# A change to a kernel

A Trainium2 kernel in raw Bass. Each change is traced through the code before it is run; then its result is given, and at the end why.

## The inputs

The reference program's inputs, by name, type and shape:

~~~text
x: float32 [2, 1024, 256]
ctx_1024: float32 [2, 154, 256]
fside_Bx16xSxS2_0: float32 [2, 16, 1024, 154]
mask_Bx16xSxS2_bk1: bool [2, 16, 1024, 154]
L0_attn_W_to: float32 [128, 256]
L0_attn_log_decay: float32 [64]
L0_attn_frequencies: float32 [64]
L0_attn_W_from: float32 [256, 128]
L0_attn_ln1_g: float32 [256]
L0_attn_ln1_b: float32 [256]
L0_attn_ln3_g: float32 [256]
L0_attn_ln3_b: float32 [256]
L0_attn_W_ffn1: float32 [1024, 256]
L0_attn_b_ffn1: float32 [1024]
L0_attn_W_ffn2: float32 [256, 1024]
L0_attn_b_ffn2: float32 [256]
L0_xattn_Wq: float32 [256, 256]
L0_xattn_bq: float32 [256]
L0_xattn_Wk: float32 [256, 256]
L0_xattn_bk: float32 [256]
L0_xattn_Wv: float32 [256, 256]
L0_xattn_bv: float32 [256]
L0_xattn_Wo: float32 [256, 256]
L0_xattn_bo: float32 [256]
L0_ffn_w1: float32 [1024, 256]
L0_ffn_conv_w: float32 [1024, 1, 3]
L0_ffn_conv_b: float32 [1024]
L0_ffn_w2: float32 [256, 1024]
L1_attn_Q: float32 [64, 256, 16]
L1_attn_K: float32 [64, 256, 16]
L1_attn_V: float32 [64, 256, 16]
L1_attn_W: float32 [256, 64, 16]
L1_xattn_q_weights: float32 [256, 16, 64]
L1_xattn_k_weights: float32 [256, 16, 64]
L1_xattn_v_weights: float32 [256, 16, 64]
L1_xattn_g_weights: float32 [256, 16, 64]
L1_xattn_g_bias: float32 [16, 64]
L1_xattn_o_weights: float32 [16, 64, 256]
L1_xattn_o_bias: float32 [256]
L1_ffn_w_gate: float32 [768, 256]
L1_ffn_w_up: float32 [768, 256]
L1_ffn_w_down: float32 [256, 768]
~~~

## The kernel

This version passes the check below. Parts that the changes do not touch are left out, as marked.

~~~python
from contextlib import ExitStack
import numpy as np
import concourse.bass as bass
from concourse import mybir
F32 = mybir.dt.float32
F32R = mybir.dt.float32r
BF16 = mybir.dt.bfloat16
U8 = mybir.dt.uint8
I16 = mybir.dt.int16
U16 = mybir.dt.uint16
ALU = mybir.AluOpType
ACT = mybir.ActivationFunctionType
AX = mybir.AxisListType
P = 128
B, S, D = 2, 1024, 256
N = B * S
NT = N // P
BT = S // P
# ... lines 19 to 21 left out
H = 16
HP = H // 2
# ... lines 24 to 31 left out
LANES = 4
WIDE = 2
class Signals:
    def __init__(self, nc, ctx):
        self.nc, self.ctx, self.made = nc, ctx, {}
    def __call__(self, name):
        if name not in self.made:
            self.made[name] = self.ctx.enter_context(self.nc.semaphore(name.replace(".", "_")))
        return self.made[name]
class Waiter:
    def __init__(self, eng, signal):
        self.eng, self.sem, self.met = eng, signal, {}
    def wait_ge(self, name, value):
        if value > self.met.get(name, 0):
            self.met[name] = value
            self.eng.wait_ge(self.sem(name), value)
# ... lines 48 to 50 left out
    def add(self, *steps):
        for step in steps:
            kind = step[0]
            self.count[kind] = self.count.get(kind, 0) + 1
            self.number[step] = self.count[kind]
            self.steps.append(step)
# ... lines 57 to 60 left out
def together(*chains):
    chains = [iter(c) for c in chains]
    while chains:
        for c in list(chains):
# ... lines 65 to 84 left out
def lane_of(L, T):
    return {0: T % LANES, 1: T // BT, 2: T // BT, 3: 2 + T // BT, 4: T % WIDE, 5: OUTPUTS.index(T) % LANES if T < BT else T % LANES, 6: 0, 7: T % LANES}[L]
def turn_room(k, L, T):
    if ("turn", L, T) in k.room:
        return k.room["turn", L, T]
# ... lines 90 to 92 left out
def norm_chain(L, T):
    if L:
        yield ("r", L, T)
    yield ("stats", L, T)
    yield ("aggr", L, T)
    yield ("unit", L, T)
    if L != 7:
        yield ("turn", L, T)
        yield ("put", L, T)
    if L == 7:
        yield ("store", T)
# ... lines 104 to 106 left out
def taken(k, L, T):
    return ("ln.act", k.ln_act["sum", L, T]) if aside(L, T) else ("ln.r", k.order.at("r", L, T))
def norm_vector(e, w, k):
    sem, at = k.sem, k.order.at
# ... lines 111 to 132 left out
    sem, at = k.sem, k.order.at
# ... lines 134 to 148 left out
    sem, at = k.sem, k.order.at
# ... lines 150 to 164 left out
def norm_scalar(e, w, k):
    sem, at = k.sem, k.order.at
    def total(L, T):
        lane, b, t = lane_of(L, T), T // BT, T % BT
        if L == 0:
            w.wait_ge("load.ffn", 64)
            e.activation(k.r4[:, lane, :], k.xt(T), ACT.Identity, accum_out=k.lst[:, lane, 0:1]).then_inc(sem("ln.act"), 1)
# ... lines 172 to 182 left out
        e.activation(k.r4[:, lane, :], ps, ACT.Identity, scale=1.0 if L == 3 else 0.1, accum_out=k.lst[:, lane, 0:1]).then_inc(sem("ln.act"), 1)
    def mean(L, T):
        s, n = k.lst[:, lane_of(L, T), :], k.ln_act["sum", L, T]
        w.wait_ge("ln.act", n)
        e.mul(s[:, 1:2], s[:, 0:1], -1.0 / D).then_inc(sem("ln.act"), 1)
    def square(L, T):
# ... lines 189 to 191 left out
        e.activation(k.ljunk[:, :], k.r4[:, lane, :], ACT.Square, bias=k.lst[:, lane, 1:2], accum_out=k.lst[:, lane, 2:3]).then_inc(sem("ln.act"), 1)
# ... lines 193 to 196 left out
    def side(L, T):
# ... lines 198 to 202 left out
        e.activation(dst, k.r4[:, lane, :], ACT.Identity, scale=k.rstd[:, lane, 1:2], bias=k.lst[:, lane, 3:4]).then_inc(sem("ln.side"), 1)
    def put(L, T):
# ... lines 205 to 208 left out
        if L in (0, 1):
            g = 4 * L
            for c in range(DC):
                m = e.activation(k.XT[:, c, T * P:(T + 1) * P], k.PS[:, bank, half + c * P:half + (c + 1) * P], ACT.Identity,
                                 scale=k.lnc[:, g + c:g + c + 1], bias=k.lnc[:, g + 2 + c:g + 3 + c])
        else:
            m = e.copy(k.XT[:, :, T * P:(T + 1) * P], k.PS[:, bank, half:half + D].rearrange("p (c q) -> p c q", c=DC))
        m.then_inc(sem("ln.put"), 1)
    return {"sum": total, "mean": mean, "square": square, "shift": shift, "side": side, "put": put}
def flips_tensor(e, w, k):
    sem = k.sem
    def flip(n):
        kind, srcs, dst, bank, by = k.flips[n]
# ... lines 222 to 247 left out
        if ("flip", n) in k.room:
            w.wait_ge(*k.room["flip", n][1:])
# ... lines 250 to 254 left out
        for q, x in enumerate(srcs):
# ... lines 256 to 258 left out
def flip_space(k, n):
    kind, srcs, dst, bank, by = k.flips[n]
    bank = k.room.get(("flip", n), (bank,))[0]
    return k.PS[:, bank, :] if srcs[0].dtype == F32 else k.PS[:, bank, :].bitcast(BF16), srcs[0].shape[0], srcs[0].shape[1]
def flip_source(k, n):
    kind, srcs, dst, bank, by = k.flips[n]
# ... lines 265 to 267 left out
def flips_scalar(e, w, k):
    sem, at = k.sem, k.order.at
    def flip(n):
# ... lines 271 to 276 left out
        else:
            e.copy(dst, src).then_inc(sem("flip.scalar"), 1)
    return {"flip": flip}
def flips_vector(e, w, k):
    sem, at = k.sem, k.order.at
# ... lines 282 to 288 left out
def opening_tiles(k, sb, sc):
# ... lines 290 to 304 left out
    k.ct = sb("ct", [P, B, D], scope=sc)
# ... lines 306 to 313 left out
def opening_order(k):
# ... lines 315 to 318 left out
    ahead, behind = [[(kind, 0, T0 + lane) for lane in range(LANES)] for T0 in (0, BT) for kind in ("stats",)]
    o.add(*ahead, *[("aggr", 0, T) for *_, T in ahead])
    for (*_, T), (*_, U) in zip(ahead, behind):
        o.add(("unit", 0, T), ("stats", 0, U), ("aggr", 0, U), ("turn", 0, T), ("put", 0, T))
    for *_, U in behind:
# ... lines 324 to 326 left out
def opening_sync(e, w, k):
    sem, a = k.sem, k.a
    def open_():
# ... lines 330 to 339 left out
        e.dma_start(k.ct[0:KT, :, :], a["ctx_1024"][:, P:S2, :].rearrange("b k d -> k b d")).then_inc(sem("load.context"), 16)
# ... lines 341 to 347 left out
        for n, name in enumerate(("bq", "bk")):
# ... lines 349 to 351 left out
def opening_scalar(e, w, k):
    sem, a = k.sem, k.a
    def open_():
        for n, name in enumerate(("ln1_g", "ln1_b", "ln3_g", "ln3_b")):
            e.dma_start(k.lnc[:, 2 * n:2 * n + 2], a["L0_attn_" + name].rearrange("(c p) -> p c", p=P)).then_inc(sem("load.x"), 16)
        for b in range(B):
            for n, name in enumerate(("log_decay", "frequencies")):
# ... lines 359 to 376 left out
    sem = k.sem
# ... lines 378 to 420 left out
    sem = k.sem
# ... lines 422 to 440 left out
    sem, at = k.sem, k.order.at
# ... lines 442 to 452 left out
def recurrence_order(k):
# ... lines 454 to 458 left out
    for n, j in enumerate(range(0, 8, 2)):
        k.flip_of("ffn", [k.w2[:, c, q * P:(q + 1) * P] for q in (j, j + 1) for c in range(2)],
                  k.W2T[:, j:j + 2, :].rearrange("p q d -> p (q d)"), n % 2 * 2, "scalar")
    first = list(range(2, len(k.flips)))
    for b in range(B):
        k.flip_of("context", [k.cm[:, b, c * P:(c + 1) * P] for c in range(DC)], k.ctxT[:, :, b * S2:b * S2 + P], 6 + b, "scalar")
    second = list(range(first[-1] + 1, len(k.flips)))
# ... lines 466 to 472 left out
    k.x0flipped = sum(by == "scalar" for *_, by in k.flips)
# ... lines 474 to 478 left out
    for n, j in enumerate(range(0, EC, 2)):
        k.flip_of("w2i", [v[:, c, q * P:(q + 1) * P] for q in (j, j + 1) for c in range(DC)],
                  k.w2i[:, j:j + 2, :].rearrange("p q d -> p (q d)"), 6 + n % 2, "scalar")
    third = list(range(second[-1] + 1, len(k.flips)))
    k.flipped = sum(by == "scalar" for *_, by in k.flips)
    o.add(("rec_in", 0), ("rec_in", 1))
    for T0 in (BT // 2, BT + BT // 2):
        o.add(*together(*[[(kind, 0, T0 + lane) for kind in ("sum", "mean", "square", "root", "shift", "side", "turn", "put")] for lane in range(LANES)]))
# ... lines 487 to 504 left out
    for n, T in enumerate(k.near_tiles):
        needs["n.query", T] = [("put", 2, T)] + ([("sum" if aside(3, k.near_tiles[n - 2]) else "r", 3, k.near_tiles[n - 2])] if n > 1 else [])
        needs["n.mix", T] = [("n.turned", T)]
        needs["sum" if aside(3, T) else "r", 3, T] = [("n.out", T)]
# ... lines 509 to 511 left out
    for c in range(1, BT + 1):
        net = Chain(o, needs, network_chain(c - 1))
        other = Chain(o, needs, first_chunk(third, x0) if c == 1 else ())
        for n in range(2 * C if c < BT else 0):
            o.add((("scan", "clip")[n % 2], c * C + n // 2))
            for chain in (net, scores, sums, ends, other):
                chain.offer(0.5)
# ... lines 519 to 528 left out
    while any(chain.step for chain in chains.values()):
        for chain in chains.values():
            chain.offer(100)
def first_chunk(third, x0):
# ... lines 533 to 535 left out
    for b in range(B):
        for i in range(5):
            yield GAPS["piece"] if b + i == 0 else 0.5, ("n.piece", b, i)
# ... lines 539 to 543 left out
GAPS = dict(value=26.5, piece=33.5, f0=3.5, f0l=8, sum1=14, shift1=6.5, turn1=4.5, up0=4.5, up=5.5, down0=6.5, down1=2, sum2=8.5, sum2l=17, shift2=6, turn2=16.5,
            turn2l=5, score=11, score1=2, top=18, top3=0.5, peak=7, mix=23, spread=11.5, normal=16.5, inv=0, back=0, out=3, sum3=18, shift3=33, r3=4.5)
class Chain:
# ... lines 547 to 551 left out
    def offer(self, passed):
        close = 1 if passed >= 100 else 0
        while self.step and all(s in self.o.number for s in self.needs.get(self.step, ())):
            self.left -= passed
            passed = 0
# ... lines 557 to 564 left out
def network_chain(t):
    pair = [b * BT + t for b in range(B)]
    late = t >= BT - 2
    def norm(L, gap, root, turn):
        beside = (("sum", gap), ("mean", 0), ("square", 0), ("root", 0), ("shift", root), ("side", 0), ("turn", turn))
        alone = (("r", gap), ("stats", 0), ("aggr", 0), ("unit", 0), ("turn", 0))
        for kind, wait in (*(beside if aside(L, t) else alone), ("put", 0)):
            for i, T in enumerate(pair):
# ... lines 573 to 583 left out
    sem, at = k.sem, k.order.at
# ... lines 585 to 622 left out
def recurrence_tensor(e, w, k):
    sem, at = k.sem, k.order.at
# ... lines 625 to 627 left out
    def tails():
        w.wait_ge("load.context", 32)
        for b in range(B):
            for c in range(DC):
                m = e.transpose(k.PS[:, 5, (b * DC + c) * 32:(b * DC + c) * 32 + KT], k.ct[0:KT, b, c * P:(c + 1) * P], k.ident[0:KT, 0:KT])
# ... lines 633 to 664 left out
def recurrence_scalar(e, w, k):
    sem, at = k.sem, k.order.at
    def absolute():
        w.wait_ge("load.ternary", 32)
        e.activation(k.wj[:, :], k.wr[0][:, :], ACT.Abs, accum_out=k.wsc[:, 0:1]).then_inc(sem("tern.scalar"), 1)
        w.wait_ge("tern.scalar", 1)
        e.activation(k.wj[:, :], k.wr[1][:, :], ACT.Abs, accum_out=k.wsc[:, 1:2]).then_inc(sem("tern.scalar"), 1)
    def tails():
        w.wait_ge("aside", 2)
        for b in range(B):
            m = e.copy(k.ctxT[:, :, b * S2 + P:(b + 1) * S2], k.PS[:, 5, b * 64:b * 64 + 64].rearrange("p (c q) -> p c q", c=DC)[:, :, 0:KT])
# ... lines 676 to 679 left out
    def tern_round():
        w.wait_ge("tern.factor", 2)
        for n in range(2):
            e.activation(k.wr[n][:, :], k.wr[n][:, :], ACT.Identity, scale=k.wsc[:, 4 + n:5 + n], bias=k.magic[:, 0:1]).then_inc(sem("tern.scalar"), 1)
    def tern_int():
        for n in range(2):
            w.wait_ge("tern.scalar", n + 3)
            e.activation(k.wi[n][:, :], k.wr[n][:, :], ACT.Identity, bias=k.magic[:, 1:2]).then_inc(sem("tern.scalar"), 1)
    def up(t, j):
# ... lines 689 to 691 left out
        e.activation(k.hT[:, j, :, :].rearrange("p b q -> p (b q)"), k.PS[:, j % 2, 0:B * P], ACT.Gelu, bias=k.b1c[:, j:j + 1]).then_inc(sem("net.gelu"), 1)
    def rec_out(c):
# ... lines 694 to 696 left out
        for b in range(B):
            for part in range(2):
                src = k.sq[b * F:(b + 1) * F, c % 2, 1, :].rearrange("p (t j) -> p t j", j=6)
                y = e.copy(k.zs[part * F:(part + 1) * F, b, :], src[:, 1:C + 1, 1 + 3 * part])
        y.then_inc(sem("rec.out"), 1)
    def rec_in(c):
# ... lines 703 to 707 left out
        e.copy(second[:, 0:C, 2], k.vr[:, c * C:(c + 1) * C])
        e.copy(second[:, 0:C, 5], k.vi[:, c * C:(c + 1) * C]).then_inc(sem("rec.in"), 1)
    return {"absolute": absolute, "tails": tails, "tern_round": tern_round, "tern_int": tern_int, "up": up, "rec_in": rec_in, "rec_out": rec_out}
def recurrence_pool(e, w, k):
    sem, at = k.sem, k.order.at
# ... lines 713 to 742 left out
def near_scores(T):
# ... lines 744 to 752 left out
    yield 0, ("n.turned", T)
# ... lines 754 to 761 left out
def near_ends(T):
    g = GAPS
    if aside(3, T):
        for kind, wait in (("sum", g["sum3"]), ("mean", 0), ("square", 0), ("root", 0), ("shift", g["shift3"]), ("side", 0)):
            yield wait, (kind, 3, T)
    else:
        for kind, wait in (("r", g["r3"]), ("stats", 0), ("aggr", 0), ("unit", 0)):
            yield wait, (kind, 3, T)
def near_tensor(e, w, k):
    sem, at, PS = k.sem, k.order.at, k.PS
# ... lines 772 to 794 left out
    def score(T, part):
# ... lines 796 to 800 left out
        w.wait_ge("n.exp", 5 * (n - 1) - 1)
# ... lines 802 to 814 left out
    def turned(T):
        n, b = at("n.query", T), T // BT
        w.wait_ge("n.q", 2 * n)
        for m in range(4):
            for j in range(4):
                y = e.matmul(PS[:, 4 + j, m * P:(m + 1) * P], k.nkT[32 * j:32 * j + 32, m, b, 0:P], k.nqT[32 * j:32 * j + 32, n % 2, m, :],
                             start=True, stop=True, skip_group_check=True)
        y.then_inc(sem("n.turned"), 1)
        for m in range(4):
            for j in range(4):
                y = e.matmul(PS[32 * j:32 * j + 32, 2 + n % 2, m * P:(m + 1) * P], k.nkT[32 * j:32 * j + 32, m, b, P:P + 32], k.nqT[32 * j:32 * j + 32, n % 2, m, :],
                             start=True, stop=True, skip_group_check=True)
        y.then_inc(sem("n.turned"), 1)
    def mix(T):
        n, b = at("n.query", T), T // BT
        w.wait_ge("n.exp", 5 * n)
# ... lines 831 to 860 left out
    return {"n.key": key, "n.value": value, "n.query": query, "n.score": score, "n.peak": peak, "n.turned": turned, "n.mix": mix, "n.spread": spread, "n.back": back, "n.out": out}
def near_scalar(e, w, k):
    sem, at, PS = k.sem, k.order.at, k.PS
    def key(m):
        w.wait_ge("n.key", m + 1)
        w.wait_ge("x0.ones", 1)
        e.activation(k.nkT[:, m, :, 0:S2], PS[:, m, 0:B * S2].rearrange("p (b s) -> p b s", b=B), ACT.Identity, bias=k.x0col[:, 4 + m:5 + m]).then_inc(sem("n.k"), 1)
    def queries(n):
        for m in range(4):
            y = e.activation(k.nqT[:, n % 2, m, :], PS[:, 2 + n % 2, m * P:(m + 1) * P], ACT.Identity, bias=k.x0qs[:, m:m + 1])
        y.then_inc(sem("n.q"), 1)
    def query(T):
        n = at("n.query", T)
        w.wait_ge("n.query", n)
        w.wait_ge("n.turned", 2 * (n - 2))
# ... lines 876 to 881 left out
    def turned(T):
        n = at("n.query", T)
        w.wait_ge("n.mix", n - 1)
        w.wait_ge("n.turned", 2 * n - 1)
        for j in range(4):
            e.activation(k.nPT[:, j, :], PS[:, 4 + j, :], ACT.Exp).then_inc(sem("n.exp"), 1)
        w.wait_ge("n.turned", 2 * n)
        e.activation(k.nPt[:, :], PS[:, 2 + n % 2, :], ACT.Exp).then_inc(sem("n.exp"), 1)
    def mix(T):
# ... lines 891 to 893 left out
        e.copy(k.nyS[:, :, :].rearrange("p m q -> p (m q)"), PS[:, 2 + n % 2, :]).then_inc(sem("n.yS"), 1)
    def back(T):
# ... lines 896 to 898 left out
        e.copy(k.nyT[:, :, :].rearrange("p c q -> p (c q)"), PS[:, 2 + n % 2, 0:D]).then_inc(sem("n.yT"), 1)
    return {"n.key": key, "n.query": query, "n.peak": peak, "n.turned": turned, "n.mix": mix, "n.back": back}
def near_vector(e, w, k):
    sem, at, PS = k.sem, k.order.at, k.PS
    def piece(b, i):
# ... lines 904 to 936 left out
    return {"n.piece": piece, "n.top": top, "n.inverse": inverse, "n.normal": normal, "r3": r}
# ... lines 938 to 961 left out
def ternary_begin():
    yield 0, ("taps", 0)
    yield 1, ("t1.steps", 0)
    for kind in ("t1.scale", "t1.round"):
        for T in range(4):
# ... lines 967 to 969 left out
def ternary_order(k):
# ... lines 971 to 993 left out
    for u in range(blocks):
# ... lines 995 to 999 left out
        for i, T in enumerate(range(4 * u, 4 * u + 4)):
            m = across + 3 + u % 2 - u // 3 + i
            put(m, ("t2.scale", T), ("t2.round", T))
# ... lines 1003 to 1006 left out
    for u in range(1, blocks):
        n = EC * (u - 1)
        put(n, ("t1.steps", u))
        for i, T in enumerate(range(4 * u, 4 * u + 4)):
            put(n + 1 + i, ("t1.scale", T))
# ... lines 1012 to 1019 left out
    for kind, m in (("cq", 8), ("ck", 11), ("cv", 13)):
# ... lines 1021 to 1024 left out
    k.room["cq", 0, 0] = (7, "t2.silu", o.at("t2.silu", 3, EC - 1))
    k.room["ck", 0, 0] = (7, "c.q", 1)
    k.room["cv", 0, 0] = (7, "c.k", 1)
    k.first = {kind: sum(k.flips[x[1]][4] == "scalar" for x in o.steps if x[0] == "flip" and x[1] < n0 + 4 * i + 4) for i, kind in enumerate(("cq", "ck", "cv"))}
# ... lines 1029 to 1031 left out
    for T in range(NT):
        k.room["turn", 4, T] = (6, "ln.put", o.at("put", 4, T) - 1)
def ternary_vector(e, w, k):
    sem, at, PS = k.sem, k.order.at, k.PS
# ... lines 1036 to 1047 left out
        for T in range(4 * u, 4 * u + 4):
# ... lines 1049 to 1053 left out
    def round1(T):
        w.wait_ge("t1.scale", T + 1)
# ... lines 1056 to 1086 left out
    def scale2(T):
# ... lines 1088 to 1090 left out
        e.tensor_tensor(k.hm_[:, T % 2, :, :], k.hs[:, u % 2, q * P:(q + 1) * P, :], bass.AP(k.rsb, q * P, [[512, P], [1, P], [0, EC]]), ALU.mult).then_inc(sem("t2.scale"), 1)
    def round2(T):
        w.wait_ge("t2.scale", T + 1)
# ... lines 1094 to 1098 left out
    return {"t1.steps": steps1, "t1.round": round1, "t2.diagonals": diagonals, "t2.conv": conv, "t2.max": most, "t2.steps": steps2, "t2.diag": diag, "t2.scale": scale2, "t2.round": round2, "r4": r}
# ... lines 1100 to 1102 left out
    sem, at, PS = k.sem, k.order.at, k.PS
# ... lines 1104 to 1152 left out
def ternary_scalar(e, w, k):
    sem, at, a, PS = k.sem, k.order.at, k.a, k.PS
# ... lines 1155 to 1160 left out
    def scale1(T):
# ... lines 1162 to 1164 left out
            w.wait_ge("t1.turn", at("t1.turn", u - 1, T % 4 // 2))
        e.activation(k.xs4[:, T % 4, :], k.xt(T), ACT.Identity, scale=k.s1[:, u % 2, 2, T % 4:T % 4 + 1], bias=k.magic[:, 0:1]).then_inc(sem("t1.scale"), 1)
    def turn1(u, hf):
        w.wait_ge("t1.turn", at("t1.turn", u, hf))
        if u >= 2:
            w.wait_ge("t1.mm", EC * (u - 1))
        e.copy(k.tqT[:, u % 2, :, hf * 256:(hf + 1) * 256], PS[:, 2 if u else 1, :].rearrange("p (c q) -> p c q", c=DC)).then_inc(sem("t1.xqT"), 1)
    def mm1(u, j):
        n = EC * u + j + 1
        w.wait_ge("load.ternary", 64)
        w.wait_ge("t1.mm", n)
        e.copy(tap(k, u, j, 1), PS[:, n % 2, :]).then_inc(sem("t1.hb"), 1)
        if by_tensor(j):
            return
        v = vector_chunk(u, j)
        if v >= RING:
            w.wait_ge("t2.silu", at("t2.silu", *chunk_of(v - RING)))
        e.activation(k.cv[:, v % RING, :], PS[:, n % 2, :], ACT.Identity, scale=k.cw[:, j, 1:2], bias=k.cw[:, j, 3:4]).then_inc(sem("t1.tap"), 1)
    def silu(u, j):
        dst = k.hs[:, u % 2, :, j]
        if u >= 2:
            w.wait_ge("t2.scale", 4 * (u - 1))
        if by_tensor(j):
            w.wait_ge("t2.conv", k.conv_pe.index((u, j)) + 1)
            e.activation(dst, PS[:, 7, :], ACT.Silu, bias=k.cw[:, j, 3:4]).then_inc(sem("t2.silu"), 1)
        else:
            v = vector_chunk(u, j)
            w.wait_ge("t2.taps", 2 * k.conv_dve.index((u, j)) + 2)
            e.activation(dst, k.cv[:, v % RING, :], ACT.Silu).then_inc(sem("t2.silu"), 1)
    def spread(u):
        w.wait_ge("t2.spread", u + 1)
        w.wait_ge("t2.scale", 4 * u)
        e.copy(k.rsb[:, :], PS[:, 3, :]).then_inc(sem("t2.rsb"), 1)
    return {"taps": taps, "t1.scale": scale1, "t1.turn": turn1, "t1.mm": mm1, "t2.silu": silu, "t2.spread": spread}
def ternary_pool(e, w, k):
    sem = k.sem
    def taps(b):
        w.wait_ge("net.down", 2 * BT)
        if b:
            w.wait_ge("n.mix", NT)
        e.memset(k.hb[:, b, :, 0:S + 2:S + 1], 0.0).then_inc(sem("zero"), 1)
    return {"taps": taps}
def causal_tiles(k, sb, sc, inner):
    k.YT = sb("YT", [P, HP, S], scope=sc)
    k.WzT = sb("WzT", [P, HP, D], scope=sc)
    k.fsrc = sb("fsrc", [P, 3 * IC * D], scope=sc)
    k.fraw = {n: k.fsrc[:, i * IC * D:(i + 1) * IC * D] for i, n in enumerate(("gate", "up", "down"))}
    k.fam = sb("fam", [P, 3, IC * D // 32], scope=sc)
    k.fs = sb("fs", [P, 3, IC * D // 32], scope=sc)
    k.wqkv = [sb(f"w{n}T", [P, DC, H * 64], scope=inner) for n in "qkv"]
    for n, (kind, srcs, dst, bank, by) in enumerate(k.flips):
        if kind in ("qk", "v"):
            k.flips[n] = (kind, srcs, k.wqkv[dst[0]][:, dst[1], dst[2] * 512:(dst[2] + 1) * 512], bank, by)
    k.wz = k.YT[:, 6:8, :]
    k.wzp = [t[:, :, :].rearrange("p n d -> p (n d)") for t in (k.r4, k.xs4)]
    k.qT = [sb(f"qT{s}", [P, S], scope=inner) for s in range(2)]
    k.kT = [sb(f"kT{s}", [P, S], scope=inner) for s in range(2)]
    k.V = [sb(f"V{s}", [P, BT, P], scope=inner) for s in range(2)]
    k.px = [sb(f"px{s}", [P, 2, S], scope=inner) for s in range(2)]
    k.pT = [sb(f"pT{s}", [P, 2 * BT, P], scope=inner) for s in range(2)]
    k.cmask = sb("cmask", [P, P], scope=inner)
    k.cm0 = sb("cm0", [P, 2, 4], scope=inner)
    k.cnm = sb("cnm", [P, 2, 4], scope=inner)
    k.cl = sb("cl", [P, 2, 4], scope=inner)
    k.crl = sb("crl", [P, 2, 4], scope=inner)
def causal_order(k):
    o = k.order
    n0 = len(k.flips)
    for n, p in enumerate(range(0, HP, 2)):
        k.flip_of("wz", [k.wzp[c][:, q * P:(q + 1) * P] for q in (p, p + 1) for c in range(DC)],
                  k.WzT[:, p:p + 2, :].rearrange("p q d -> p (q d)"), 4 + n % 2, ("vector", "scalar")[n % 2])
    wz = [[("wzp",)]] + [[("flip", n)] for n in range(n0, len(k.flips))]
    o.add(("causal_load", 2), ("causal_setup",))
    rounds = causal_rounds()
    beside = [[] for _ in rounds]
    for u in range(0, 2 * HP, 2):
        n = ROUNDS * u // 2
        for gap, x in ((0, ("cq", u + 1, 0)), (0, ("ck", u + 1, 0)), (1, ("cq", u + 1, 1)), (2, ("ck", u + 1, 1)), (3, ("cv", u + 1, 0)), (4, ("cv", u + 1, 1)),
                       (4, ("cq", u + 2, 0)), (5, ("ck", u + 2, 0)), (6, ("cq", u + 2, 1)), (7, ("ck", u + 2, 1)), (8, ("cv", u + 2, 0)), (8, ("cv", u + 2, 1))):
            if x[1] < 2 * HP:
# ... lines 1245 to 1269 stand in the diff
    for step in o.steps:
        ends = []
        if step[0] in ("cq", "ck", "cv"):
            ends = [(step, "c." + step[0][1], o.at(*step))]
        elif step[0] == "zout" and step[1] < BT:
            ends = [(step, "ln.r", o.at("r", 5, step[1]))]
        elif step[0] == "flip" and k.flips[step[1]][0] == "wz":
            by = k.flips[step[1]][4]
            ends = [(step, "flip." + by, sum(k.flips[x[1]][4] == by for x in o.steps if x[0] == "flip" and x[1] <= step[1]))]
        elif step[0] == "turn" and step[1] == 5 and step[2] < BT:
# ... lines 1280 to 1286 stand in the diff
        for key, name, value in ends:
            if key in k.room:
                continue
            n = len(causal) % 3
            causal.append(key)
            k.room[key] = ((4, 5, 7)[n], *free[n])
            free[n] = (name, value)
def tail_order(k):
    o = k.order
    o.add(("x.setup",), ("x.fetch", 0))
    extra = []
    for n, nm in enumerate(k.fraw):
        extra += [[("f.weight", n, i)] for i in range(4)]
        n0 = len(k.flips)
        if nm == "down":
            u = k.fraw[nm].rearrange("p (c d) -> p c d", c=DC)
            for i, m in enumerate(range(0, IC, 2)):
                k.flip_of(nm, [u[:, c, q * P:(q + 1) * P] for q in (m, m + 1) for c in range(DC)],
                          k.wdT[:, m:m + 2, :].rearrange("p m d -> p (m d)"), 2 + i % 2, "scalar")
        else:
            u = k.fraw[nm].rearrange("p (c d) -> p c d", c=IC)
            for i, (d, m) in enumerate((d, m) for d in range(DC) for m in range(2)):
                k.flip_of(nm, [u[:, c, d * P:(d + 1) * P] for c in range(3 * m, 3 * m + 3)], k.wT[nm][:, d, m * 384:(m + 1) * 384], 2 + i % 2, "scalar")
        extra += [[("flip", i)] for i in range(n0, len(k.flips))]
    extra, late = extra[:12], extra[12:]
    for m in range(HP):
        extra.append([("x.key", m)] + ([("x.value", m // 4, (0, 512)[m // 2 % 2])] if m % 2 else []))
        extra += late[:2]
        late = late[2:]
    extra += late
    chains = [[[("zout", T)], [("r", 5, T), ("stats", 5, T), ("aggr", 5, T)], [("unit", 5, T), ("turn", 5, T), ("put", 5, T)]] for T in range(BT, NT)]
    rounds = len(chains) + 2
    for n in range(rounds):
        o.add(*[step for i, chain in enumerate(chains) if 0 <= n - i < 3 for step in chain[n - i]])
        for _ in range(len(extra) * (n + 1) // rounds - len(extra) * n // rounds):
            o.add(*extra[_ + len(extra) * n // rounds])
    for T in range(BT, NT):
        k.room["turn", 5, T] = (T % 2, "ln.r", o.at("r", 5, T))
    o.meet()
ROUNDS = 9
OUTPUTS = (4, 2, 5, 1, 6, 0, 7, 3)
def causal_rounds():
    out = []
    for u in range(0, 2 * HP, 2):
        for v in (u, u + 1):
            out += [[(v, 4), (v, 2)], [(v, 5), (v, 1)], [(v, 6), (v, 0)], [(v, 7)]]
            if v == u:
                out.append([(u, 3), (u + 1, 3)])
    return out
class Rounds:
    def __init__(self):
        self.tiles = causal_rounds()
        self.before = [sum(len(x) for x in self.tiles[:n]) for n in range(len(self.tiles) + 1)]
    def places(self, n):
        start = 0
        for t, (u, qt) in enumerate(self.tiles[n]):
            yield t, u, qt, start
            start += qt + 1
    def scored(self, n, t, h):
        return 2 * self.before[n] + 2 * t + h + 1
    def passed(self, n, t, h):
        return 2 * self.before[n] + h * len(self.tiles[n]) + t + 1
    def slot(self, n, t=0):
        return n % 2 * 2 + t
def causal_column(n, t):
    tiles = causal_rounds()[n]
    return 1 - t if len(tiles) == 2 and tiles[0][0] == tiles[1][0] else t
def causal_groups(n):
    blocks = [(h, t, j) for h in (1, 0) for t, (_, qt) in enumerate(causal_rounds()[n]) for j in range(qt + 1)]
    return [blocks[i:i + 4] for i in range(0, len(blocks), 4)]
def causal_tensor(e, w, k):
    sem, at, PS, rounds = k.sem, k.order.at, k.PS, Rounds()
    def cq(u, blk):
        b, pair = u // HP, u % HP
        bank, name, value = k.room["cq", u, blk]
        w.wait_ge(name, value)
        if u == 0:
            w.wait_ge("flip.scalar", k.first["cq"])
            w.wait_ge("ln.put", at("put", 4, 3 + 4 * blk))
        for c in range(DC):
            y = e.matmul(PS[:, bank, :], k.wqkv[0][:, c, pair * P:(pair + 1) * P], k.XT[:, c, b * S + blk * 512:b * S + (blk + 1) * 512], start=c == 0, stop=c == DC - 1)
        y.then_inc(sem("c.qmm"), 1)
    def ck(u, blk):
        b, pair = u // HP, u % HP
        bank, name, value = k.room["ck", u, blk]
        w.wait_ge(name, value)
        if u == 0:
            w.wait_ge("flip.scalar", k.first["ck"])
            w.wait_ge("ln.put", at("put", 4, 3 + 4 * blk))
        for c in range(DC):
            y = e.matmul(PS[:, bank, :], k.wqkv[1][:, c, pair * P:(pair + 1) * P], k.XT[:, c, b * S + blk * 512:b * S + (blk + 1) * 512], start=c == 0, stop=c == DC - 1)
        y.then_inc(sem("c.kmm"), 1)
    def cv(u, hf):
        b, pair = u // HP, u % HP
        bank, name, value = k.room["cv", u, hf]
        w.wait_ge(name, value)
        if u == 0:
            w.wait_ge("flip.scalar", k.first["cv"])
            w.wait_ge("ln.put", at("put", 4, 3 + 4 * hf))
        for q in range(4):
            t0 = b * S + (hf * 4 + q) * P
            for c in range(DC):
                y = e.matmul(PS[:, bank, q * P:(q + 1) * P], k.XT[:, c, t0:t0 + P], k.wqkv[2][:, c, pair * P:(pair + 1) * P], start=c == 0, stop=c == DC - 1)
        y.then_inc(sem("c.vmm"), 1)
    def cs(n):
        for t, u, qt, start in rounds.places(n):
            w.wait_ge("c.q", at("cq", u, qt // 4))
            w.wait_ge("c.k", at("ck", u, qt // 4))
            c0, c1 = start * P, (start + qt + 1) * P
            for lo in [c0] + ([512] if c0 < 512 < c1 else []):
                hi = min(c1, (lo // 512 + 1) * 512)
                for h in range(2):
                    if n:
                        w.wait_ge("c.exp", rounds.passed(n - 1, (len(rounds.tiles[n - 1]) - 1) * (lo // 512), h))
                    rows_ = slice(h * 64, (h + 1) * 64)
                    y = e.matmul(PS[:, 2 * h + lo // 512, lo % 512:lo % 512 + hi - lo], k.qT[u % 2][rows_, qt * P:(qt + 1) * P], k.kT[u % 2][rows_, lo - c0:hi - c0],
                                 start=True, stop=True, skip_group_check=True)
                    if hi == c1:
                        y.then_inc(sem("c.score"), 1)
    def ct(n):
        starts = [start for *_, start in rounds.places(n)]
        for i, group in enumerate(causal_groups(n)):
            bank, name, value = k.room["ct", n, i]
            w.wait_ge(name, value)
            for q, (h, t, j) in enumerate(group):
                w.wait_ge(("c.normal0", "c.normal1")[h], rounds.before[n] + t + 1)
                y = e.transpose(PS[:, bank, q * P:(q + 1) * P], k.px[n % 2][:, h, (starts[t] + j) * P:(starts[t] + j + 1) * P], k.ident[:, :])
            y.then_inc(sem("c.turn"), 1)
    def cp(n):
        for i in range(len(causal_groups(n))):
            by, m, _ = k.piece["ct", n, i]
            w.wait_ge("c.pT." + by, m)
        w.wait_ge("c.y", n)
        for t, u, qt, start in rounds.places(n):
            w.wait_ge("c.v", at("cv", u, qt // 4))
            c = causal_column(n, t) * P
            for j in range(qt + 1):
                for h in range(2):
                    y = e.matmul(PS[h * 64:(h + 1) * 64, 6, c:c + P], k.V[u % 2][:, j, h * 64:(h + 1) * 64], k.pT[n % 2][:, (1 - h) * BT + start + j, :],
                                 start=j == 0, stop=j == qt, skip_group_check=True)
        y.then_inc(sem("c.pv"), 1)
    def zout(T):
        t, bank = T % BT, T % 2
        w.wait_ge("c.y", ROUNDS * HP // 2 * (T // BT + 1))
        for by in ("scalar", "vector"):
            w.wait_ge("flip." + by, k.turned[by])
        if T < BT:
            bank, name, value = k.room["zout", T]
            w.wait_ge(name, value)
        elif t >= 2:
            w.wait_ge("ln.put", at("put", 5, T - 2))
        for p in range(HP):
            y = e.matmul(PS[:, bank, 0:D], k.YT[:, p, t * P:(t + 1) * P], k.WzT[:, p, :], start=p == 0, stop=p == HP - 1)
        y.then_inc(sem("c.zout"), 1)
    return {"cq": cq, "ck": ck, "cv": cv, "cs": cs, "ct": ct, "cp": cp, "zout": zout}
def causal_scalar(e, w, k):
    sem, at, PS, rounds = k.sem, k.order.at, k.PS, Rounds()
    def cq(u, blk):
        w.wait_ge("c.qmm", at("cq", u, blk))
        w.wait_ge("t2.conv", len(k.conv_pe))
        e.mul(k.qT[u % 2][:, blk * 512:(blk + 1) * 512], PS[:, k.room["cq", u, blk][0], :], -1.0 / 256).then_inc(sem("c.q"), 1)
# ... lines 1448 to 1467 stand in the diff
        if len(tiles) == 1:
            e.copy(k.YT[:, u % HP, qt * P:(qt + 1) * P], PS[:, 6, 0:P]).then_inc(sem("c.y"), 1)
            return
        if u == v:
            dst = k.YT[:, u % HP, :].rearrange("p (t q) -> p t q", q=P)[:, low:qt + 1:qt - low, :]
# ... lines 1473 to 1479 stand in the diff
        w.wait_ge("load.wz", 16)
        for c in range(DC):
            e.tensor_copy(k.wzp[c].rearrange("p (h v) -> p h v", h=H), k.wz[:, c, :].rearrange("p (v h) -> p h v", h=H)).then_inc(sem("wzp"), 1)
    def ck(u, blk):
        w.wait_ge("c.kmm", at("ck", u, blk))
        w.wait_ge("t2.scale", 12)
        e.tensor_copy(k.kT[u % 2][:, blk * 512:(blk + 1) * 512], PS[:, k.room["ck", u, blk][0], :]).then_inc(sem("c.k"), 1)
    def cv(u, hf):
        w.wait_ge("c.vmm", at("cv", u, hf))
        w.wait_ge("t2.scale", 12)
        e.tensor_copy(k.V[u % 2][:, hf * 4:hf * 4 + 4, :].rearrange("p j v -> p (j v)"), PS[:, k.room["cv", u, hf][0], :]).then_inc(sem("c.v"), 1)
    earlier = {}
    def cs(n):
        w.wait_ge("zeroed", 4)
        w.wait_ge("c.exp", 2 * rounds.before[max(n - 1, 0)])
        for h in range(2):
            row = PS[:, 2 * h:2 * h + 2, :].rearrange("p b q -> p (b q)")
            for t, u, qt, start in rounds.places(n):
                slot, mid = rounds.slot(n, t), (start + qt) * P
                last, most = row[:, mid:mid + P], k.cm0[:, h, slot:slot + 1]
                w.wait_ge("c.score", rounds.scored(n, t if mid < 512 else len(rounds.tiles[n]) - 1, h))
                if qt:
                    earlier[n, t, h] = len(earlier) + 1
                    e.tensor_reduce(most, row[:, start * P:mid], AX.X, ALU.min).then_inc(sem("c.before"), 1)
# ... lines 1504 to 1514 stand in the diff
        w.wait_ge("c.exp", rounds.passed(n, many - 1, h))
        e.reciprocal(k.crl[:, h, slot:slot + many], k.cl[:, h, slot:slot + many]).then_inc(sem("c.rl"), 1)
        if h == 0:
            return
        w.wait_ge("c.rl", 2 * n + 2)
        for t, u, qt, start in rounds.places(n):
            x = k.px[n % 2][:, 1, start * P:(start + qt + 1) * P]
            e.tensor_scalar(x, x, k.crl[:, 1, slot + t:slot + t + 1], None, ALU.mult).then_inc(sem("c.normal1"), 1)
    def r(L, T):
        w.wait_ge("c.zout", at("zout", T))
        if T in OUTPUTS[LANES:]:
            w.wait_ge("ln.unit", at("unit", 5, OUTPUTS[OUTPUTS.index(T) - LANES]))
        e.scalar_tensor_tensor(k.r4[:, lane_of(5, T), :], PS[:, k.room["zout", T][0] if T < BT else T % 2, 0:D], 1.0 / 16, k.xt(T), ALU.mult, ALU.add).then_inc(sem("ln.r"), 1)
    return {"wzp": wzp, "ck": ck, "cv": cv, "cs": cs, "ct": ct, "cn": cn, "r5": r}
def causal_pool(e, w, k):
    sem, rounds = k.sem, Rounds()
    def setup():
        e.memset(k.cmask[:, :], 0.0).then_inc(sem("zeroed"), 1)
        w.wait_ge("zeroed", 3)
        e.affine_select(out=k.cmask[:, :], in_=k.cmask[:, :], compare_op=ALU.is_ge, fill=-NEG, base=0, pattern=[[-1, P]], channel_multiplier=1).then_inc(sem("zeroed"), 1)
    def cn(n, h):
        if h:
            return
        w.wait_ge("c.rl", 2 * n + 1)
        for t, u, qt, start in rounds.places(n):
            x, slot = k.px[n % 2][:, 0, start * P:(start + qt + 1) * P], rounds.slot(n, t)
            e.tensor_scalar(x, x, k.crl[:, 0, slot:slot + 1], None, ALU.mult).then_inc(sem("c.normal0"), 1)
    return {"causal_setup": setup, "cn": cn}
def causal_sync(e, w, k):
    sem, a = k.sem, k.a
    def load(part):
        if part < 2:
            w.wait_ge("t2.silu", k.order.at("t2.silu", *((1, EC - 1), (3, 3))[part]))
            for n in ((0, 1), (2,))[part]:
                e.dma_start(k.raw[n], a["L1_attn_" + "QKV"[n]].rearrange("q d h -> q (d h)")).then_inc(sem(("load.qk", "load.v")[part]), 16)
            return
        e.dma_start(k.wz, a["L1_attn_W"].rearrange("(c p) v h -> p c (v h)", p=P)).then_inc(sem("load.wz"), 16)
        for nm in k.fraw:
            c = DC if nm == "down" else IC
            e.dma_start(k.fraw[nm].rearrange("p (c d) -> p c d", c=c), a["L1_ffn_w_" + nm].rearrange("(c p) d -> p c d", p=P)).then_inc(sem("load.swiglu"), 16)
    return {"causal_load": load}
GROUP = 6
def cross_tiles(k, sb, sc):
    k.x1w = {n: sb("x1" + n, [P, DC, H * 64], scope=sc) for n in "qkvg"}
    k.x1o = sb("x1o", [P, HP, D], scope=sc)
    k.x1gb = sb("x1gb", [P, HP], scope=sc)
    k.x1bo = sb("x1bo", [P, D], scope=sc)
    k.xkT = sb("xkT", [P, HP, B * S2], scope=sc)
    k.xV = [sb(f"xV{b}", [P, H * 64], scope=sc) for b in range(B)]
    k.xVt = [sb(f"xVt{b}", [P, HP, P], scope=sc) for b in range(B)]
    k.xnm = sb("xnm", [P, H], scope=sc)
    k.xsm = sb("xsm", [P, H], scope=sc)
    k.xrl = sb("xrl", [P, H], scope=sc)
    y, z, f = k.YT[:, :, :].rearrange("p m s -> p (m s)"), k.WzT[:, :, :].rearrange("p m d -> p (m d)"), k.fsrc
    k.xqT = y[:, 0:1024].rearrange("p (m q) -> p m q", m=HP)
    k.xPm = y[:, 1024:3072].rearrange("p (h q) -> p h q", h=H)
    k.xPT = y[:, 3072:5632].rearrange("p (n q) -> p n q", n=20)
    k.xS = y[:, 5632:5632 + H * S2].rearrange("p (h s) -> p h s", h=H)
    k.xyT = z[:, 0:1024].rearrange("p (m q) -> p m q", m=HP)
    k.xgT = z[:, 1024:2048].rearrange("p (m q) -> p m q", m=HP)
    k.xbs = [sb("xbs0", [P, H, S2], scope=sc), f[:, 0:H * S2].rearrange("p (h s) -> p h s", h=H)]
    k.xmk = [sb("xmk0", [P, H, S2], U8, scope=sc), f[:, 2560:2560 + H * S2 // 4].bitcast(U8).rearrange("p (h s) -> p h s", h=H)]
    k.xPt = f[:, 3584:4096].rearrange("p (h j) -> p h j", h=H)
def score_heads(n, p):
    return range(GROUP * n + p, min(H, GROUP * (n + 1)), 2)
def score_count(k, g, n, p):
    return 2 * (k.order.at("x.score", g, n) - 1) + p + 1
def score_place(k, g, n, h):
    j = (h - GROUP * n) // 2
    return h % 2 + 2 * (k.order.at("x.score", g, n) % 2), slice(j * S2, (j + 1) * S2)
def cross_order(k):
    o = k.order
    o.add(("x.clear",), ("x.fetch", 1), ("x.query", 0, 0), ("x.query", 0, 1))
    for g in range(NT + 1):
        new, old = g < NT, g > 0
        if old:
            o.add(("x.turn", g - 1, 0), ("x.turn", g - 1, 1))
        if new:
            o.add(("x.score", g, 0))
        if old:
# ... lines 1595 to 1604 left out
            o.add(("turn", 6, g - 2), ("put", 6, g - 2), ("f.tile", g - 2))
# ... lines 1606 to 1615 left out
    T = NT - 1
# ... lines 1617 to 1620 left out
def cross_rooms(k):
    free, k.xroom = {}, {}
    for step in k.order.steps:
        name = {"x.query": "x.qT", "x.gate": "x.gT", "x.mix": "x.y", "x.turn": "x.pT"}.get(step[0])
# ... lines 1625 to 1628 left out
def cross_tensor(e, w, k):
    sem, at, PS = k.sem, k.order.at, k.PS
# ... lines 1631 to 1657 left out
    def score(g, n):
        b = g // BT
        w.wait_ge("x.kT", HP)
# ... lines 1661 to 1679 left out
    def mix(g, tail):
        b = g // BT
        banks = [k.xroom["x.mix", g, n][0] for n in range(2)]
        if tail:
            for m in range(HP):
# ... lines 1685 to 1687 left out
                if m >= HP - 2:
# ... lines 1689 to 1692 left out
        w.wait_ge("x.pT", at("x.turn", g, 4))
        for m in range(HP):
# ... lines 1695 to 1698 left out
    def out(g):
# ... lines 1700 to 1703 left out
        for m in range(HP):
            y = e.matmul(PS[:, 7, D:2 * D], k.xyT[:, m, :], k.x1o[:, m, :], start=m == 0, stop=m == HP - 1)
        y.then_inc(sem("x.out"), 1)
    return {"x.key": key, "x.value": value, "x.query": query, "x.score": score, "x.turn": turn, "x.gate": gate, "x.mix": mix, "x.out": out}
def cross_scalar(e, w, k):
    sem, at, PS = k.sem, k.order.at, k.PS
# ... lines 1710 to 1712 left out
    def key(m):
        w.wait_ge("x.key", m + 1)
        e.copy(k.xkT[:, m, :], PS[:, 4 + m % 2, 0:B * S2]).then_inc(sem("x.kT"), 1)
# ... lines 1716 to 1718 left out
    def score(g, n):
        if g:
            w.wait_ge("x.normal", at("x.normal", g - 1, n > 0))
        for p in range(2):
            w.wait_ge("x.max", score_count(k, g, n, p))
            for h in score_heads(n, p):
                y = e.activation(k.xS[:, h, :], k.xS[:, h, :], ACT.Exp, scale=-1.0, bias=k.xnm[:, h:h + 1], accum_out=k.xsm[:, h:h + 1])
            y.then_inc(sem("x.exp"), 1)
    def gate(g, hf):
# ... lines 1728 to 1731 left out
        for q in range(4):
            m = 4 * hf + q
            y = e.activation(k.xgT[:, m, :], PS[:, bank, q * P:(q + 1) * P], ACT.Tanh, scale=0.5, bias=k.x1gb[:, m:m + 1])
        y.then_inc(sem("x.gT"), 1)
    return {"x.setup": setup, "x.key": key, "x.query": query, "x.score": score, "x.gate": gate}
def cross_vector(e, w, k):
    sem, at, PS = k.sem, k.order.at, k.PS
# ... lines 1739 to 1762 left out
    def normal(g, hh):
        h0 = 8 * hh
        w.wait_ge("x.exp", score_count(k, g, 1 + hh, 1))
# ... lines 1766 to 1769 left out
    def turn(g, n):
        w.wait_ge("x.turn", at("x.turn", g, n))
        e.tensor_copy(k.xPT[:, 4 * n:4 * n + 4, :].rearrange("p n q -> p (n q)"), PS[:, k.xroom["x.turn", g, n][0], :]).then_inc(sem("x.pT"), 1)
    def mix(g, odd):
        w.wait_ge("x.mix", at("x.mix", g, odd))
        w.wait_ge("x.gT", at("x.gate", g, 1))
        e.scalar_tensor_tensor(k.xyT[:, odd:HP:2, :], k.xgT[:, odd:HP:2, :], 1.0, PS[:, k.xroom["x.mix", g, odd][0], :].rearrange("p (m q) -> p m q", m=4),
# ... lines 1777 to 1783 left out
    sem, at = k.sem, k.order.at
# ... lines 1785 to 1803 left out
    sem, a, at = k.sem, k.a, k.order.at
# ... lines 1805 to 1830 left out
def swiglu_order(k):
# ... lines 1832 to 1852 left out
    ahead, second = LANES, 2
    o.add(("f.acc", 3), ("f.gm", 3), *[("f.up", v) for v in range(ahead)], ("f.step", 3))
    o.add(*[("f.second", v) for v in range(second)])
    for v in range(PARTS):
# ... lines 1857 to 1859 left out
        if v + ahead < PARTS:
            o.add(("f.up", v + ahead))
# ... lines 1862 to 1870 left out
    sem, a, at = k.sem, k.a, k.order.at
# ... lines 1872 to 1879 left out
def swiglu_vector(e, w, k):
    sem, at, PS = k.sem, k.order.at, k.PS
    bl = IC * D // 32
    s = lambda n: k.stp[:, n:n + 1]
    def weight(n, i):
        v = list(k.fraw.values())[n].rearrange("p (b q) -> p b q", q=32)
# ... lines 1886 to 1941 left out
    def projected(h, v):
        w.wait_ge("f.copy", HALF * at("f.max", h, v))
# ... lines 1944 to 1970 left out
def swiglu_tensor(e, w, k):
    sem, at, PS = k.sem, k.order.at, k.PS
# ... lines 1973 to 1979 left out
    def mm(h, v, m):
        n, i, m = at("f.mm", h, v, m), v // 2, v % 2 * HALF + m
        w.wait_ge("f.in", i + 1)
        w.wait_ge("f.copy", n - 4)
# ... lines 1984 to 1995 left out
def swiglu_scalar(e, w, k):
    sem, at, PS = k.sem, k.order.at, k.PS
    s = lambda n: k.stp[:, n:n + 1]
    up = k.magic[:, 0:1]
    def input_(i):
        x = k.XT[:, :, i * 512:(i + 1) * 512]
        w.wait_ge("f.step", SCALES[0])
        e.activation(x, x, ACT.Identity, scale=s(5), bias=up).then_inc(sem("f.scaled"), 1)
    def mm(h, v, m):
        n, i, m = at("f.mm", h, v, m), v // 2, v % 2 * HALF + m
        w.wait_ge("f.mm", n)
        e.copy((k.G, k.U)[h][:, m, i * 512:(i + 1) * 512], PS[:, (n - 1) % 4, :]).then_inc(sem("f.copy"), 1)
    def even(v):
# ... lines 2009 to 2014 left out
        e.activation(k.sg[:, v % 3, :, :], q, ACT.Sigmoid, scale=s(1)).then_inc(sem("f.sigmoid"), 1)
# ... lines 2016 to 2023 left out
    def round_(T):
        g = k.G[:, :, T * P:(T + 1) * P]
        w.wait_ge("f.step", SCALES[4])
        e.activation(g, g, ACT.Identity, scale=s(9), bias=up).then_inc(sem("f.scaled"), 1)
# ... lines 2028 to 2058 left out
def build(nc, a, out):
    ctx = ExitStack()
    with ctx:
        ctx.enter_context(nc.allow_non_contiguous_dma(reason="small vectors, read as columns"))
        k = Kernel()
        k.a, k.out, k.sem, k.order = a, out, Signals(nc, ctx), Order()
# ... lines 2065 to 2067 left out
        k.PS = ctx.enter_context(nc.psum_tensor("PS", [P, 8, 512], F32))
# ... lines 2069 to 2088 left out
        k.room = {}
# ... lines 2090 to 2114 left out
        for step in k.order.steps:
            if step[0] in ("sum", "mean", "square", "shift"):
# ... lines 2117 to 2120 left out
        for t in range(BT):
            for b in range(B):
                for L in (1, 2):
                    k.room["turn", L, b * BT + t] = (0, *taken(k, L, BT + t))
# ... lines 2125 to 2131 left out
        for step in k.order.steps:
            if step[0] == "flip":
                bank, by = k.flips[step[1]][3:5]
                k.flip_free[step[1]] = {"scalar": 0, "vector": 0, **held.get(bank, {})}
                count[by] += 1
                held[bank] = {by: count[by]}
# ... lines 2138 to 2163 left out
~~~

## The check

Each version is built for the chip and then run in the instruction-level simulator with its race detector on. The run must end, and the outputs must be finite and agree with the reference within bounds. A version can fail by a data race, a semaphore race, a deadlock, NaN or inf, wrong values, a read of memory that it has not written, or a refusal by the build. The simulator fills memory that was never written with NaN and refuses most reads of bytes that still belong to an earlier tile.

## Change 1, to the kernel above

~~~diff
--- before.py
+++ after.py
@@ -1245,25 +1245,28 @@
                 beside[n + gap].append(x)
     for i, steps in enumerate(wz):
         beside[ROUNDS + i] += steps
-    ahead = HP // 2 * ROUNDS + 2
+    ahead = HP // 2 * ROUNDS + 1
     for i, T in enumerate(OUTPUTS):
-        chain, n = list(norm_chain(5, T)), ahead + max(i // 2 - 1, 0)
-        beside[n] += ([("zout", T)] if i > 1 else []) + chain[:3]
+        chain, n = list(norm_chain(5, T)), ahead + i // 2
+        beside[n] += [("zout", T)] + chain[:3]
         beside[n + 1].append(chain[3])
         beside[n + 2] += chain[4:]
     o.add(("cq", 0, 1), ("ck", 0, 1), ("cv", 0, 1))
     for n in range(len(rounds)):
         o.add(("cs", n))
-        if n == ahead:
-            o.add(*[("zout", T) for T in OUTPUTS[:2]])
         if n >= 2:
             o.add(("cp", n - 2))
-        o.add(("cn", n, 0), *beside[n])
+        o.add(("cn", n, 0))
         if n >= 1:
             o.add(("ct", n - 1))
-        o.add(("cn", n, 1))
+        o.add(("ce", n))
+        if n >= 2:
+            o.add(("cy", n - 2))
+        if n >= 1:
+            o.add(("ctl", n - 1))
+        o.add(("cn", n, 1), *beside[n])
     n = len(rounds) - 1
-    o.add(("ct", n), ("cp", n - 1), ("cp", n))
+    o.add(("ct", n), ("ctl", n), ("cp", n - 1), ("cy", n - 1), ("cp", n), ("cy", n))
     o.meet()
     k.turned = {by: sum(k.flips[x[1]][4] == by for x in o.steps if x[0] == "flip") for by in ("scalar", "vector")}
     k.piece, causal, free, made = {}, [], [("c.q", 0)] * 3, [0, 0]
@@ -1280,7 +1283,7 @@
             ends = [(step, "ln.put", o.at("put", *step[1:]))]
         elif step[0] == "ct":
             for i in range(len(causal_groups(step[1]))):
-                by = min(sum(made) % 3, 1)
+                by = int(i != 2)
                 made[by] += 1
                 k.piece[step + (i,)] = (("vector", "scalar")[by], made[by], sum(made))
                 ends.append((step + (i,), ("c.pT.vector", "c.pT.scalar")[by], made[by]))
@@ -1448,20 +1451,26 @@
     def cs(n):
         if n >= 2:
             w.wait_ge("c.turn", k.piece["ct", n - 2, len(causal_groups(n - 2)) - 1][2])
-        for h in range(2):
-            row = PS[:, 2 * h:2 * h + 2, :].rearrange("p b q -> p (b q)")
-            w.wait_ge("c.max", rounds.passed(n, len(rounds.tiles[n]) - 1, h))
-            for t, u, qt, start in rounds.places(n):
-                c0, c1, slot = start * P, (start + qt + 1) * P, rounds.slot(n, t)
-                e.activation(k.px[n % 2][:, h, c0:c1], row[:, c0:c1], ACT.Exp, scale=-1.0, bias=k.cnm[:, h, slot:slot + 1],
-                             accum_out=k.cl[:, h, slot:slot + 1]).then_inc(sem("c.exp"), 1)
+        exps(n, 0)
+    def ce(n):
+        exps(n, 1)
+    def exps(n, h):
+        row = PS[:, 2 * h:2 * h + 2, :].rearrange("p b q -> p (b q)")
+        w.wait_ge("c.max", rounds.passed(n, len(rounds.tiles[n]) - 1, h))
+        for t, u, qt, start in rounds.places(n):
+            c0, c1, slot = start * P, (start + qt + 1) * P, rounds.slot(n, t)
+            e.activation(k.px[n % 2][:, h, c0:c1], row[:, c0:c1], ACT.Exp, scale=-1.0, bias=k.cnm[:, h, slot:slot + 1],
+                         accum_out=k.cl[:, h, slot:slot + 1]).then_inc(sem("c.exp"), 1)
     def ct(n):
-        for i, group in enumerate(causal_groups(n)):
-            by, _, m = k.piece["ct", n, i]
-            if by == "scalar":
-                w.wait_ge("c.turn", m)
-                e.copy(k.pT[n % 2][:, 4 * i:4 * i + len(group), :].rearrange("p b q -> p (b q)"), PS[:, k.room["ct", n, i][0], 0:len(group) * P]).then_inc(sem("c.pT.scalar"), 1)
-    def cp(n):
+        for i in range(2):
+            turned(n, i)
+    def ctl(n):
+        turned(n, 3)
+    def turned(n, i):
+        group, (_, _, m) = causal_groups(n)[i], k.piece["ct", n, i]
+        w.wait_ge("c.turn", m)
+        e.copy(k.pT[n % 2][:, 4 * i:4 * i + len(group), :].rearrange("p b q -> p (b q)"), PS[:, k.room["ct", n, i][0], 0:len(group) * P]).then_inc(sem("c.pT.scalar"), 1)
+    def cy(n):
         tiles = rounds.tiles[n]
         (u, qt), (v, low) = tiles[0], tiles[-1]
         w.wait_ge("c.pv", n + 1)
@@ -1473,7 +1482,7 @@
         else:
             dst = k.YT[:, u % HP:v % HP + 1, qt * P:(qt + 1) * P]
         e.copy(dst, PS[:, 6, 0:2 * P].rearrange("p (t q) -> p t q", q=P)).then_inc(sem("c.y"), 1)
-    return {"cq": cq, "cs": cs, "ct": ct, "cp": cp}
+    return {"cq": cq, "cs": cs, "ce": ce, "ct": ct, "ctl": ctl, "cy": cy}
 def causal_vector(e, w, k):
     sem, at, PS, rounds = k.sem, k.order.at, k.PS, Rounds()
     def wzp():
@@ -1504,11 +1513,9 @@
                     w.wait_ge("c.before", earlier[n, t, h])
                 e.tensor_tensor_reduce(last, last, k.cmask[:, :], 1.0, most if qt else -NEG, ALU.add, ALU.min, k.cnm[:, h, slot:slot + 1]).then_inc(sem("c.max"), 1)
     def ct(n):
-        for i, group in enumerate(causal_groups(n)):
-            by, _, m = k.piece["ct", n, i]
-            if by == "vector":
-                w.wait_ge("c.turn", m)
-                e.tensor_copy(k.pT[n % 2][:, 4 * i:4 * i + len(group), :].rearrange("p b q -> p (b q)"), PS[:, k.room["ct", n, i][0], 0:len(group) * P]).then_inc(sem("c.pT.vector"), 1)
+        group, (_, _, m) = causal_groups(n)[2], k.piece["ct", n, 2]
+        w.wait_ge("c.turn", m)
+        e.tensor_copy(k.pT[n % 2][:, 8:8 + len(group), :].rearrange("p b q -> p (b q)"), PS[:, k.room["ct", n, 2][0], 0:len(group) * P]).then_inc(sem("c.pT.vector"), 1)
     def cn(n, h):
         many, slot = len(rounds.tiles[n]), rounds.slot(n)
         w.wait_ge("c.normal0", rounds.before[max(n - 1, 0)])
~~~

### Trace

1. Hunks in order.
- Order hunk: `ahead` goes from 38 to 37, and the zout/r/stats/aggr chain of tile i goes to round `ahead + i // 2`. `beside[n]` moves behind `cn(n,1)`. New steps `ce`, `cy`, `ctl` join the rounds, and `cy`, `ctl` the tail.
- Piece hunk: `by = int(i != 2)`, so vector copies group 2 and scalar copies groups 0, 1, 3. It touches `c.pT.*`, `k.piece` and banks 4, 5, 7.
- Scalar hunk: `cs` keeps the h=0 exps and `ce` takes h=1. `ct` copies groups 0 and 1, `ctl` copies group 3, and `cp` becomes `cy`.
- Dict hunk: the new names are registered.
- Vector hunk: `ct` copies only group 2, into `pT[..., 8:8+len]`.

2. Number of groups. A round has tiles 4+2, 5+1, 6+0, 7 or 3+3, which give 5+3, 6+2, 7+1, 8 or 4+4 = 8 blocks per head. That is 16 blocks and always four groups of four. The fixed indices 0, 1, 2, 3 cover them all. h=1 comes first, so groups 0 and 1 fill pT 0..7 and groups 2 and 3 fill 8..15. `cp` reads `(1 - h) * BT + start + j`, so h=0 reads 8..15. Vector's literal 8 equals 4*2, and the data stays where the reader expects it.

3. Copy counts. For each `ct` step `made[1]` rises for i=0, 1, 3 and `made[0]` for i=2. For round 0 the scalar values are 1, 2, 3 and the vector value is 1; round 1 gives 4, 5, 6 and 2; round 71 gives 214, 215, 216 and 72. Scalar's queue runs ct(m): 0, 1, then ctl(m): 3, then ct(m+1), which is the same order. `sum(made)` is 4m+i+1, matching one `c.turn` increment per group on TensorE, and both copy paths wait for exactly that `m`. Each semaphore has one incrementing engine.

4. Exp counts. `passed(n,t,h)` assumes h=0 over all tiles, then h=1. Scalar runs cs(n), ct(n-1), ce(n), and only the two exp steps increment `c.exp`. In round 0: 1, 2 for h=0, then 3, 4 for h=1. Vector `cn(n,0)` waits for `passed(n, many-1, 0)`, and `cn(n,1)` waits for the h=1 value made by ce(n), earlier in the list. `cs` on TensorE for round n needs ce(n-1), from the round before.

5. Could ce(n) overwrite px too early? The wait `c.turn >= piece["ct", n-2, 3][2]` stands at the top of scalar `cs(n)`, ahead of `ce(n)` on the same queue. All transposes of px[n%2] from round n-2 are complete by then. The `cl` slots were read by the reciprocals that lead to those transposes, so they are covered as well.

6. Could the engines deadlock in a round? The list is cs(n), cp(n-2), cn(n,0), ct(n-1), ce(n), cy(n-2), ctl(n-1), cn(n,1), beside.
- TensorE ct(n-1), groups 0 and 1, needs `c.normal1` of n-1, from cn(n-1,1). Groups 2 and 3 need `c.normal0`, which Pool makes after c.rl = 2(n-1)+1. Both are from round n-1.
- The banks rotate by three: group 3 takes the bank of group 0, freed by scalar `ct(n-1)` without any need of ctl. Group 0 of the next ct waits at most for the last entries of beside, or for group 1 if beside is empty. Those are earlier steps.
- cp(n-2) needs pT of n-2: ctl(n-2) ran in round n-1. It also needs c.y >= n-2, from cy(n-3) in round n-1.
- cy(n-2) waits for c.pv n-1, from cp(n-2), earlier in this round.
Every wait points to an earlier step, or to the producer half of the same step. No cycle closes.

7. The tail: ct(71), ctl(71), cp(70), cy(70), cp(71), cy(71). cp(71) needs c.y 71, from cy(70), ahead of it. c.pT.scalar 216 comes from ctl(71). In the tail, zout(8) waits for c.y 72, so banks 0 to 3 are drained of exps on scalar's in-order queue, and the copies of 4, 5, 7 precede cp(71).

8. pT reuse: copies of ct(n) wait for `c.turn` of TensorE's ct(n) in round n+1. TensorE issued cp(n-2), the last reader of pT[n%2], in round n. The Trainium skill's page on TensorE states that MATMULs start and complete in program order, so the reader is finished.

9. Does beside after ct break a load? cq(1,0) and ck(1,0) are at the end of round 0 and are first used by cs(4). cq(1,1) is in round 1, ck(1,1) in round 2, used by cs(5). cq(2,1) is in 6, ck(2,1) in 7, cs(9) follows. cv(2,0) and cv(2,1) end round 8, and cp(9) stands in round 11. Overwrites: cq(2,0) at round 4 follows cs(4), the last reader of q block 0 of u=0. cv(1,0) at round 3 on a later pair (n+3) follows cp(n-1), run in round n+1. Scalar or vector writes wait for `c.qmm`/`c.kmm`/`c.vmm`, issued behind those readers.

10. Suspicion: zout for batch 0 one round earlier, before YT is whole? zout(4) sits in beside[37] and waits for c.y >= 9*8//2 = 36, that is cy(35). cp(35) and cy(35) both stand in round 37 ahead of beside. YT is complete, with no hang.

11. Suspicion: does batch 1 overwrite YT columns before zout reads them? cp(36) (qt 4, 2) is in round 38; zout 4 and 2 end round 37. cp(37) (5, 1) is in round 39; zout 5 and 1 end 38. cp(38) (6, 0) is in 40; zout 6 and 0 end 39. cp(39) (7) is in 41 and cp(40) (3) in 42; zout 7 and 3 end 40. The matching cy waits `c.pv` from a cp issued behind the zout reads, so in-order PE completion closes all eight, with no slack round for the first six.

12. Norm lanes. r(6), i=4, in round 39 waits for unit(4), in round 38. r(7) in 40 waits for unit(5), in 39. r(3) waits for unit(1), in 39. turn(4) and put(4) are in 39, ahead of unit(6) in 40. turn(5) in 40 is ahead of unit(7) in 41. The waits inside unit are left out, yet no needed order is inverted. put(5,T) writes XT of batch 0, whose cq readers (u<8) were issued by round 31; turn follows them on TensorE. wzp in r4/xs4 is flipped in rounds 10 to 13, before r(4), and zout waits for `k.turned`.

13. Operands: the copies are PSUM to SBUF on scalar and vector with the old shapes, and Pool's `cn` writes only px. Bank 6 is read by cy(n) before cp(n+1), which waits for c.y n+1. No PSUM bank gains a second unordered user. `Order.meet`, the dispatcher and the late room code are left out; the printed dictionaries hold each new name once, on scalar.

14. Weighing: no fault was found. The riskiest access is cy(36) writing YT over columns zout(4) and zout(2) read. It is closed by `w.wait_ge("c.pv", n + 1)` with cp(36) behind beside[37] on TensorE. The forecast is a pass, with the remaining risk in the unprinted lines.

Verdict before the run: it passes the check (chance of passing: 88 in 100).

### Result

The version passed the check. It also gave the right result on a Trainium2 chip.

## Why change 1 passed

A near version failed with a data race:

~~~text
RaceCondition: Single-core race (core 0)
READ(YT) without proper synchronization with prior op WRITE(YT) which is Activation instruction #1184, but this READ is only synchronized with Activation instructions through #1181.
Prior Instruction I-11669 : ACT TensorCopy wait:S[c_pv]>=37 out=[dt.float32@YT_set+256:[[8192, 128], [256, 2], [1, 128]]] in=[dt.float32@PS_set+3072:[[4096, 128], [1, 256]]]  update:S[c_y]++1
[cut]
~~~

From that version to this one:

~~~diff
--- before.py
+++ after.py
@@ -1246,7 +1246,7 @@
     for i, steps in enumerate(wz):
         beside[ROUNDS + i] += steps
-    ahead = HP // 2 * ROUNDS + 2
+    ahead = HP // 2 * ROUNDS + 1
     for i, T in enumerate(OUTPUTS):
-        chain, n = list(norm_chain(5, T)), ahead + max(i // 2 - 1, 0)
+        chain, n = list(norm_chain(5, T)), ahead + i // 2
         beside[n] += [("zout", T)] + chain[:3]
         beside[n + 1].append(chain[3])
~~~

The easiest place to break is batch 1 overwriting YT columns that batch 0's output projection still has to read. In this version `ahead` is 37, so `zout` of tiles 4 and 2 closes round 37, behind `cy(35)`. Its wait on `c.y` asks for 36, which `cy(35)` supplies. `cp(36)`, in the same tile columns, is only in round 38. `cy(36)` waits for `c.pv` 37, raised by that `cp(36)`. The skill's TensorE page has matmuls start and complete in program order, so the `zout` readers are finished before YT is written.

The near version kept `ahead` at 38 with `max(i // 2 - 1, 0)`, and `zout` of tiles 4 and 2 stood in `beside[38]`, behind `cp(36)`. The message prints the writer: `wait:S[c_pv]>=37`, at offset 256 with step 256, count 2. That is `cy(36)` on columns of tiles 2 and 4. The wait for `c.y` 36 does not cover it. The message does not name the reader; it is likely `zout` of 4 or 2. The kernel before the change had the same `ahead`, but `if n == ahead:` placed these two ahead of `cp(n - 2)`.

The rule is the code's own count and the checker's message.

The trace in hindsight. Step 11 decided it, with step 10 for the count of 36; the near run confirms that pair as the danger.

Step 11 is false in "with no slack round for the first six": `zout` of tile 7 is in round 40 and `cp(39)` in 41, so seven have none; only tile 3 has one, `cp(40)` being in 42.

Step 6 is false in "at most for the last entries of beside, or for group 1 if beside is empty": `beside[1]` holds only `cq(1,1)`, so group 0 of `ct(1)` takes the bank of group 2 of `ct(0)`. That step is still earlier, and no cycle follows.

The pass settles for the simulator the doubts in steps 12 and 13 about the waits inside unit, `meet` and the unprinted room code, which rested on left-out lines.

To carry over. When a reader's step is moved in a software-pipelined order and its wait is a fixed count, recompute both sides: the last writer it needs must come before it, and the next writer of the same columns must be ordered after it, for a compute reader for instance by the reader's own increment or by the increment of a later compute instruction on the reader's engine.
